# A change to a kernel

A Trainium2 kernel in Tile for eight cores. Each change is traced through the code before it is run; then its result is given, and at the end why.

## The inputs

From the reference program:

~~~python
kernel_name = 'mk_hybrid_d1_jaxref_r8_95f911'
~~~

The reference program's inputs, by name, type and shape, before any split over the cores:

~~~text
L0_attn_a_x: bfloat16 [2, 1024, 128]
L0_attn_a_W_kv_down: bfloat16 [128, 128]
L0_attn_a_W_k_up: bfloat16 [128, 128]
L0_attn_a_W_v_up: bfloat16 [128, 128]
L0_attn_a_W_q: bfloat16 [128, 128]
L0_attn_a_W_q_rope: bfloat16 [128, 32]
L0_attn_a_W_k_rope: bfloat16 [128, 32]
L0_attn_a_W_o: bfloat16 [128, 128]
L0_attn_b_qkv_weights: bfloat16 [128, 384]
L0_ffn_router_w: bfloat16 [8, 128]
L0_ffn_w1: bfloat16 [8, 128, 512]
L0_ffn_b1: bfloat16 [8, 512]
L0_ffn_w2: bfloat16 [8, 512, 128]
L0_ffn_b2: bfloat16 [8, 128]
~~~

## The kernel

This version passes the check below.

~~~python
import numpy as np
import ml_dtypes
from concourse import mybir
import concourse.bass as bass
BF = mybir.dt.bfloat16
F32 = mybir.dt.float32
AF = mybir.ActivationFunctionType
ALU = mybir.AluOpType
AX = mybir.AxisListType
EPS = 1e-5
CAP = 257
GROUPS = [list(range(8))]
def input_shard_spec():
    return {"L0_attn_a_x": ("core_a", None, None)}
def _bf(a):
    return np.ascontiguousarray(np.asarray(a, dtype=np.float32).astype(ml_dtypes.bfloat16))
def _constants():
    p = np.arange(128)
    ident = np.eye(128)
    s2 = np.zeros((128, 128))
    for a in range(2):
        for b in range(2):
            for r in range(32):
                s2[64 + 32 * a + r, 64 + 32 * b + r] = 1
    m127 = np.eye(128)
    m127[127, :] = -1
    m127[:, 127] = 0
    blk = (p[:, None] // 64 == p[None, :] // 64) * 1.0
    hma = np.where(p[:, None] < 64, (p[:, None] // 8 == np.arange(8)[None, :]), 1.0)
    hmb = (p[:, None] % 16 == np.arange(16)[None, :]) * 1.0
    cst = np.concatenate([ident, s2, m127, blk, hma, hmb], axis=1)
    inv = 1.0 / 10000.0 ** (np.arange(0, 32, 2, dtype=np.float32) / 32)
    inv = inv.astype(np.float32)
    f = np.concatenate([inv, inv])
    def table(t, head):
        ang = (t.astype(np.float32)[None, :] * f[:, None]).astype(np.float32)
        return np.concatenate([np.full((64, len(t)), head), np.cos(ang), np.sin(ang)], axis=0)
    kt = table(np.arange(1024), 1.0)
    m = np.arange(256)
    per_core = []
    for c in range(4):
        t = 128 * (m // 32) + 4 * (m % 32) + c
        mask = (p[:, None] <= 4 * np.arange(32)[None, :] + c) * 1.0
        pick = (p[:, None] < 16) * (p[:, None] % 8 == 2 * c + p[None, :] // 64) * 1.0
        own = (p[:, None] == 4 * np.arange(32)[None, :] + c) * 1.0
        per_core.append(np.concatenate([table(t, 0.0), mask, pick, own], axis=1))
    j = p % 64
    q = 1.0 / 64
    cf = np.stack([j * q, j * q**2 - q, -q + 0 * j, j * q**3 - q**2, -q**2 + 0 * j,
                   (p < 64) * q**3, (p >= 64) * q**3, (p == 0) * 1.0, (p == 64) * 1.0,
                   np.full(128, EPS), np.full(128, -0.5)] + [np.full(128, -0.5)] * 5, axis=1)
    return _bf(cst), _bf(kt), _bf(np.stack(per_core)), np.ascontiguousarray(cf.astype(np.float32))
def kernel(tc, ins, outs):
    nc = tc.nc
    x = ins["L0_attn_a_x"]
    out = outs[0]
    cst_np, kt_np, pc_np, cf_np = _constants()
    cst_d = nc.inline_tensor(cst_np, name="cst")
    kt_d = nc.inline_tensor(kt_np, name="ktab")
    pc_d = nc.inline_tensor(pc_np, name="percore")
    cf_d = nc.inline_tensor(cf_np, name="cf")
    pid = nc.partition_id()
    c = pid % 4
    r0 = (pid // 4) * 4
    with tc.sbuf_pool(name="sb", bufs=1) as sb, \
            tc.sbuf_pool(name="wk", bufs=2) as wk, \
            tc.psum_pool(name="big", bufs=6) as big, \
            tc.psum_pool(name="sm", bufs=2) as sm, \
            tc.manual_schedule():
        def t(shape, dt, name):
            return sb.tile(shape, dt, name=name)
        def w(shape, dt, name, bufs=2):
            return wk.tile(shape, dt, name=name, bufs=bufs)
        def ps(shape, dt=F32):
            return sm.tile(shape, dt, name="ps")
        def psbig(shape, dt=F32):
            return big.tile(shape, dt, name="pb")
        early = [True]
        def ph(shape, dt=F32):
            return psbig(shape, dt) if early[0] else ps(shape, dt)
        V, A, P, PE = nc.vector, nc.scalar, nc.gpsimd, nc.tensor
        xb = t([128, 8, 128], BF, "xb")
        xv = x[0].rearrange("(a p) d -> p a d", p=128)
        cst = t([128, 536], BF, "cst_s")
        wd = t([128, 128], BF, "wd")
        fr = t([128, 320], BF, "fr")
        wq = t([128, 160], BF, "wq")
        kt = t([128, 1024], BF, "kt")
        pc = t([128, 448], BF, "pc")
        cf = t([128, 16], F32, "cf")
        nc.sync.dma_start(out=xb[:, 0:4, :], in_=xv[:, 0:4, :])
        A.dma_start(out=wd[:], in_=ins["L0_attn_a_W_kv_down"][:, :])
        A.dma_start(out=cst[:], in_=cst_d[:, :])
        zer = t([128, 512], BF, "zer")
        V.memset(zer[:], 0.0)
        epst = t([128, 1], F32, "epst")
        V.memset(epst[:], EPS)
        dum = t([128, 1], F32, "dum")
        P.dma_start(out=wq[:, 0:128], in_=ins["L0_attn_a_W_q"][:, :])
        P.dma_start(out=wq[:, 128:160], in_=ins["L0_attn_a_W_q_rope"][:, :])
        A.dma_start(out=fr[:, 0:128], in_=ins["L0_attn_a_W_k_up"][:, :])
        A.activation(out=dum[:], in_=epst[:], func=AF.Sqrt)
        A.dma_start(out=fr[:, 128:160], in_=ins["L0_attn_a_W_k_rope"][:, :])
        A.dma_start(out=fr[:, 192:320], in_=ins["L0_attn_a_W_v_up"][:, :])
        nc.sync.dma_start(out=xb[:, 4:8, :], in_=xv[:, 4:8, :])
        nc.sync.dma_start(out=pc[:], in_=pc_d[bass.ds(c, 1), :, :].rearrange("o p f -> p (o f)"))
        nc.sync.dma_start(out=kt[:, 0:512], in_=kt_d[:, 0:512])
        nc.sync.dma_start(out=kt[:, 512:1024], in_=kt_d[:, 512:1024])
        nc.sync.dma_start(out=cf[:], in_=cf_d[:, :])
        wo = t([128, 128], BF, "wo")
        nc.sync.dma_start(out=wo[:], in_=ins["L0_attn_a_W_o"][:, :])
        rw = t([8, 128], BF, "rw")
        nc.sync.dma_start(out=rw[:], in_=ins["L0_ffn_router_w"][:, :])
        w1 = t([128, 8, 512], BF, "w1")
        w1b = t([127, 8, 512], BF, "w1b")
        w1d = ins["L0_ffn_w1"]
        nc.sync.dma_start(out=w1[0:127, :, :], in_=w1d[:, 0:127, :].rearrange("e d h -> d e h"))
        nc.sync.dma_start(out=w1[127:128, :, :], in_=ins["L0_ffn_b1"][:, :].unsqueeze(0))
        nc.sync.dma_start(out=w1b[:], in_=w1d[:, 127:128, :].rearrange("e o h -> o e h").broadcast_to([127, 8, 512]))
        wqkv = t([128, 384], BF, "wqkv")
        nc.sync.dma_start(out=wqkv[:], in_=ins["L0_attn_b_qkv_weights"][:, :])
        w2 = t([128, 8, 4, 128], BF, "w2")
        nc.sync.dma_start(out=w2[:], in_=ins["L0_ffn_w2"][:, :, :].rearrange("e (k p) d -> p e k d", k=4))
        b2 = t([1, 8, 128], BF, "b2")
        nc.sync.dma_start(out=b2[:], in_=ins["L0_ffn_b2"][:, :].unsqueeze(0))
        ident, s2, m127, blk = (cst[:, 128 * i:128 * i + 128] for i in range(4))
        hmas, hmbs = cst[:, 512:520], cst[:, 520:536]
        mask, pick, own = pc[:, 256:288], pc[0:16, 288:416], pc[:, 416:448]
        wqa = t([128, 2, 128], BF, "wqa")
        wqr = t([128, 128], BF, "wqr")
        P.memset(wqa[:], 0.0)
        P.memset(wqr[:], 0.0)
        va = t([128, 8, 16, 9], BF, "va")
        P.memset(va[:, :, :, 8:9], 1.0)
        hma = t([128, 8, 128], BF, "hma")
        hmb = t([128, 16, 128], BF, "hmb")
        ones = t([128, 128], BF, "ones")
        onesf = t([128, 128], F32, "onesf")
        pt = [t([128, 4, 16, 128], BF, "pt0"), t([128, 8, 16, 128], BF, "pt1")]
        zf = [t([128, 128], BF, f"zf{i}") for i in range(2)]
        nh = t([128, 4], F32, "nh")
        V.memset(nh[:], -0.5)
        def rstd(mv, n, name):
            ve = w([128, n], F32, "ve" + name)
            V.tensor_scalar_add(ve[:], mv[:, :, 1], EPS)
            r = w([128, n], F32, "rs" + name)
            P.tensor_tensor(r[:], ve[:], nh[:, 0:n], ALU.pow)
            return r
        def stats(srcs, name):
            n = len(srcs)
            st = w([128, n, 6], F32, "st" + name)
            mv = w([128, n, 2], F32, "mv" + name)
            for a, s in enumerate(srcs):
                V.bn_stats(st[:, a, :], s)
            for a in range(n):
                V.bn_aggr(mv[:, a, :], st[:, a, :])
            return mv
        warm = psbig([128, 512])
        def fill(n, dst=None):
            for _ in range(n):
                PE.matmul((warm if dst is None else dst)[:], lhsT=zer[:, 0:128], rhs=zer[:], start=True, stop=True)
        fill(6)
        tp = ps([128, 128], BF)
        PE.transpose(tp[:], wd[:], ident)
        wdT = t([128, 128], BF, "wdT")
        A.copy(wdT[:], tp[:])
        P.tensor_copy(wqr[:, 64:96], wq[:, 128:160])
        P.tensor_copy(wqr[:, 112:128], wq[:, 128:144])
        P.tensor_copy(wqa[:, :, 0:64], wq[:, 0:128].rearrange("p (g f) -> p g f", g=2))
        P.tensor_copy(hma[:], hmas.unsqueeze(2).broadcast_to([128, 8, 128]))
        V.tensor_scalar_mul(wqr[:, 96:112], wq[:, 144:160], -1.0)
        mv0 = stats([xb[:, a, :] for a in range(4)], "x0")
        sd = w([128, 4], F32, "sd")
        A.activation(out=sd[:], in_=mv0[:, :, 1], func=AF.Sqrt, bias=epst[:])
        r0_ = w([128, 4], F32, "r0_")
        V.reciprocal(r0_[:], sd[:])
        P.tensor_scalar_mul(fr[:, 160:176], fr[:, 144:160], -1.0)
        P.tensor_copy(fr[:, 176:192], fr[:, 128:144])
        A.activation(out=dum[:], in_=sd[:, 0:1], func=AF.Exp)
        fill(5)
        fp = ps([128, 320])
        PE.matmul(fp[:], lhsT=wdT[:], rhs=fr[:], start=True, stop=True)
        wka = t([128, 2, 128], BF, "wka")
        wva = t([128, 128], BF, "wva")
        A.copy(wka[:, :, 0:64], fp[:, 0:128].rearrange("p (g f) -> p g f", g=2))
        A.copy(wka[:, :, 64:128], fp[:, 128:192].unsqueeze(1).broadcast_to([128, 2, 64]))
        A.copy(wva[:], fp[:, 192:320])
        ztA = t([128, 1024], BF, "ztA")
        ka = t([128, 2, 1024], BF, "ka")
        zo = t([128, 2, 128], BF, "zo")
        qa = [t([128, 2, 8, 128], BF, f"qa{i}") for i in range(2)]
        zz = [t([128, 4, 128], BF, f"zz{q}") for q in range(2)]
        def z_norm(q, mv, r, a, eng):
            eng.tensor_scalar(zz[q][:, a, :], xb[:, 4 * q + a, :], mv[:, a, 0:1], r[:, a:a + 1], ALU.subtract, ALU.mult)
        def own_z(hf, eng_copy):
            tz = ph([128, 128])
            for i in range(4):
                PE.matmul(tz[:, 32 * i:32 * i + 32], lhsT=zz[hf][:, i, :], rhs=own, start=(i == 0), stop=(i == 3), skip_group_check=True)
            eng_copy(zo[:, hf, :], tz[:])
        def q_proj(hf):
            qp = ps([128, 128])
            PE.matmul(qp[:], lhsT=wqr[:], rhs=zo[:, hf, :], start=True, stop=True)
            pr = w([128, 128], BF, "pr")
            V.tensor_mul(pr[:], qp[:], pc[:, 128 * hf:128 * hf + 128])
            return pr
        def q_sum(hf, pr, eng_copy):
            qp2 = ps([128, 2, 128])
            for g in range(2):
                PE.matmul(qp2[:, g, :], lhsT=wqa[:, g, :], rhs=zo[:, hf, :], start=(g == 0), stop=False, skip_group_check=True)
            for g in range(2):
                PE.matmul(qp2[:, g, :], lhsT=s2, rhs=pr[:], start=False, stop=True, skip_group_check=True)
            qb = w([128, 2, 128], BF, "qb")
            eng_copy(qb[:], qp2[:])
            return qb
        def q_expand(hf, qb, u, g=None):
            for gg in (range(2) if g is None else (g,)):
                V.tensor_mul(qa[hf][:, gg, :, 64 * u:64 * u + 64], qb[:, gg, 64 * u:64 * u + 64].unsqueeze(1).broadcast_to([128, 8, 64]), hma[:, :, 0:64])
        def k_first():
            kp = ph([128, 2, 128])
            for g in range(2):
                PE.matmul(kp[:, g, :], lhsT=wka[:, g, :], rhs=ztA[:, 0:128], start=True, stop=True)
            V.tensor_mul(ka[:, :, 0:128], kp[:], kt[:, 0:128].unsqueeze(1).broadcast_to([128, 2, 128]))
        def k_rest(g):
            kp = ph([128, 384])
            PE.matmul(kp[:], lhsT=wka[:, g, :], rhs=ztA[:, 128:512], start=True, stop=True)
            V.tensor_mul(ka[:, g, 128:512], kp[:], kt[:, 128:512])
        def z_trans(q, eng_copy):
            tz = ps([128, 4, 128], BF)
            for a in range(4):
                PE.transpose(tz[:, a, :], zz[q][:, a, :], ident)
            eng_copy(ztA[:, 512 * q:512 * q + 512], tz[:].rearrange("p a f -> p (a f)"))
        def k_proj(q, g):
            kp = ph([128, 512])
            PE.matmul(kp[:], lhsT=wka[:, g, :], rhs=ztA[:, 512 * q:512 * q + 512], start=True, stop=True)
            V.tensor_mul(ka[:, g, 512 * q:512 * q + 512], kp[:], kt[:, 512 * q:512 * q + 512])
        def v_proj(q, eng_copy):
            vp = ph([128, 4, 128])
            for a in range(4):
                J = 4 * q + a
                PE.matmul(vp[:, a, :], lhsT=ztA[:, 128 * J:128 * J + 128], rhs=wva[:], start=True, stop=True)
            eng_copy(va[:, 4 * q:4 * q + 4, :, 0:8], vp[:].rearrange("p a (h f) -> p a h f", h=16))
        def drain(*gens):
            live = list(gens)
            while live:
                live = [g for g in live if next(g, StopIteration) is not StopIteration]
        fill(3)
        for a in range(4):
            z_norm(0, mv0, r0_, a, V)
        z_trans(0, A.copy)
        own_z(0, A.copy)
        mv1 = stats([xb[:, 4 + a, :] for a in range(4)], "x1")
        r1_ = rstd(mv1, 4, "x")
        fill(1)
        pr = q_proj(0)
        fill(1)
        qb = q_sum(0, pr, A.copy)
        fill(1)
        k_first()
        fill(3)
        q_expand(0, qb, 0)
        q_expand(0, qb, 1)
        for a in range(4):
            z_norm(1, mv1, r1_, a, V)
        k_rest(0)
        def pool_fills():
            for J, n in ((1, 32), (2, 64), (3, 96)):
                P.memset(pt[0][:, J, :, 0:n], 0.0)
            P.memset(ones[:], 1.0)
            P.memset(onesf[:], 1.0)
            for J, n in ((1, 32), (2, 64), (3, 96)):
                P.memset(pt[1][:, J + 4, :, 0:n], 0.0)
            for i in range(2):
                P.memset(zf[i][:, 127:128], 1.0)
        pool_fills()
        wqb = t([128, 128], BF, "wqb")
        wkb = t([128, 8, 2, 32], BF, "wkb")
        def pool_late():
            P.tensor_copy(hmb[:], hmbs.unsqueeze(2).broadcast_to([128, 16, 128]))
            P.tensor_copy(wqb[:].rearrange("d (b h) -> d b h", b=8), wqkv[:, 0:128].rearrange("d (h b) -> d b h", b=8))
            P.memset(wkb[:], 0.0)
            for par in range(2):
                P.tensor_copy(wkb[:, :, par, 16 * par:16 * par + 16], wqkv[:, 128:256].rearrange("d (h j) -> d j h", j=8))
        early[0] = False
        class Attn:
            def __init__(self, k_lhsT, q_rhs, scale, pre=None):
                self.k, self.q, self.scale, self.pre = k_lhsT, q_rhs, scale, pre
                self.units = []
                for hf in range(2):
                    b = 4 * hf
                    tri = [("p", b, 0), ("p", b, 2), ("p", b + 1, 2), ("s", b + 1, b + 3), ("p", b + 2, 2)]
                    full = [("p", J, il) for J in range(b) for il in (0, 2)]
                    done = [[], [b], [], [b + 1], [b + 2, b + 3]] + [[J] if il else [] for _, J, il in full]
                    for (kind, J, o), d in zip(tri + full, done):
                        if kind == "p":
                            msk = [(J, o)] if J == b + o else []
                            self.units.append((hf, ("p", J, o, 0), [], []))
                            self.units.append((hf, ("p", J, o, 1), msk, d))
                        else:
                            self.units.append((hf, ("s", J, J - b, 0), [(J, J - b)], []))
                            self.units.append((hf, ("s", o, o - b, 0), [(o, o - b)], d))
                self.acc = [None, None]
                self.bank = [None, None]
                self.n = [0, 0]
            def front(self, idx):
                hf, (kind, J, o, g), _, _ = self.units[idx]
                P_ = pt[hf]
                if kind == "p":
                    s = psbig([128, 8, 64])
                    PE.matmul(s[:], lhsT=self.k(g, J), rhs=self.q(hf, g, 32 * o, 64), start=True, stop=True)
                    A.activation(out=P_[:, J, 8 * g:8 * g + 8, 32 * o:32 * o + 64], in_=s[:], func=AF.Exp, scale=self.scale)
                else:
                    s = psbig([128, 16, 32])
                    for g in range(2):
                        PE.matmul(s[:, 8 * g:8 * g + 8, :], lhsT=self.k(g, J), rhs=self.q(hf, g, 32 * o, 32), start=True, stop=True)
                    A.activation(out=P_[:, J, :, 32 * o:32 * o + 32], in_=s[:], func=AF.Exp, scale=self.scale)
            def domask(self, idx):
                hf, _, msk, _ = self.units[idx]
                for JJ, il in msk:
                    sl = pt[hf][:, JJ, :, 32 * il:32 * il + 32]
                    V.tensor_mul(sl, sl, mask.unsqueeze(1).broadcast_to([128, 16, 32]))
            def back(self, idx):
                hf, _, _, dn = self.units[idx]
                nJ = 4 if hf == 0 else 8
                for J in dn:
                    if self.acc[hf] is None:
                        self.bank[hf] = ph([128, 512])
                        self.acc[hf] = self.bank[hf][:, 0:144].rearrange("p (h f) -> p h f", h=16)
                    acc = self.acc[hf]
                    first = self.n[hf] == 0
                    self.n[hf] += 1
                    for h in range(16):
                        PE.matmul(acc[:, h, :], lhsT=pt[hf][:, J, h, :], rhs=va[:, J, h, :], start=(first and h == 0), stop=(self.n[hf] == nJ), skip_group_check=True)
                return self.n[hf] == nJ and dn
            def run(self, sides, post):
                N = len(self.units)
                self.av = 0
                for idx in range(N):
                    self.front(idx)
                    if idx > 1:
                        self.domask(idx - 2)
                    if idx % 2:
                        sides[:] = [g for g in sides if next(g, StopIteration) is not StopIteration]
                    lag = 6 if idx < 20 else 4 if idx < 28 else 3
                    while self.av <= idx - lag:
                        if self.back(self.av):
                            sides.append(post(0))
                        self.av += 1
                for idx in range(N - 2, N):
                    self.domask(idx)
                drain(*sides)
        rT = t([128, 8], BF, "rT")
        xr = [t([128, 128], F32, f"xr{i}") for i in range(2)]
        def router_weights():
            tpr = ps([128, 8], BF)
            PE.transpose(tpr[:], rw[:], ident[0:8, 0:8])
            rT0 = t([128, 8], BF, "rT0")
            V.tensor_copy(rT0[:], tpr[:])
            yield
            rp2 = ps([128, 8])
            PE.matmul(rp2[:], lhsT=m127, rhs=rT0[:], start=True, stop=True)
            V.tensor_scalar_mul(rT[:], rp2[:], 0.5)
            yield
        def w1_prep():
            for e in range(8):
                V.tensor_sub(w1[0:127, e], w1[0:127, e], w1b[:, e])
                yield
        class Moe:
            def __init__(self, tag):
                self.tag = tag
                self.zT = [None, None]
                self.sc = t([128, 2, 8], F32, "sc" + tag)
                self.SCT = [t([16, 8, 128], BF, f"SCT{tag}{i}") for i in range(2)]
                self.s0 = t([128, 512], F32, "s0" + tag)
                self.y = [None, None]
                self.bc = [None, None]
            def front(self, hf, src):
                mv = stats([src[:]], "m")
                r = rstd(mv, 1, "m")
                yield
                V.tensor_scalar(zf[hf][:, 0:127], src[:, 0:127], mv[:, 0, 0:1], r[:, 0:1], ALU.subtract, ALU.mult)
                yield
                tz = ps([128, 128], BF)
                PE.transpose(tz[:], zf[hf][:], ident)
                self.zT[hf] = w([128, 128], BF, "zT")
                V.tensor_copy(self.zT[hf][:], tz[:])
                yield
                lp = ps([128, 8])
                PE.matmul(lp[:], lhsT=self.zT[hf][:], rhs=rT[:], start=True, stop=True)
                nm = w([128, 1], F32, "nm")
                V.tensor_reduce(nm[:], lp[:], axis=AX.X, op=ALU.max, negate=True)
                th = w([128, 8], F32, "th")
                A.activation(out=th[:], in_=lp[:], func=AF.Tanh, bias=nm[:])
                yield
                V.tensor_scalar(th[:], th[:], -1.0, 1.0, ALU.mult, ALU.add)
                V.reciprocal(th[:], th[:])
                ex = w([128, 8], F32, "ex")
                sm_ = w([128, 1], F32, "sm_")
                e2 = w([128, 8], F32, "e2")
                V.tensor_scalar(e2[:], th[:], 2.0, -8.0, ALU.mult, ALU.add, accum_out=sm_[:])
                V.tensor_scalar(ex[:], th[:], 2.0, -1.0, ALU.mult, ALU.add)
                V.reciprocal(sm_[:], sm_[:])
                hl = w([128, 16], BF, "hl")
                V.tensor_scalar_mul(hl[:, 0:8], ex[:], sm_[:, 0:1])
                V.scalar_tensor_tensor(hl[:, 8:16], ex[:], sm_[:, 0:1], hl[:, 0:8], ALU.mult, ALU.subtract)
                yield
                tl = ps([16, 128], BF)
                PE.transpose(tl[:], hl[:], ident)
                hT = w([16, 128], BF, "hT")
                V.tensor_copy(hT[:], tl[:])
                with tc.collective(replica_groups=GROUPS, shared_outs=[self.SCT[hf][:]], sems=1) as cc:
                    inc = cc.remote_dma_broadcast_einops(self.SCT[hf][:], hT[:], remote_sem=cc.sems[0], repeat="R p f -> S p R f")
                    cc.wait_inc(cc.sems[0], inc, acquire=[self.SCT[hf][:]])
                V.tensor_add(self.sc[:, hf, :], hl[:, 0:8], hl[:, 8:16])
                yield
            def spread(self, hf):
                if hf == 0:
                    yield
                    yield
                bc = ps([128, 4, 128])
                PE.matmul(bc[:], lhsT=pick, rhs=self.SCT[hf][:, bass.ds(r0, 4), :], start=True, stop=True)
                if hf == 0:
                    V.tensor_copy(self.s0[:], bc[:].rearrange("p a f -> p (a f)"))
                self.bc[hf] = bc
                yield
            def search(self):
                q = 1.0 / 64
                junk = w([128, 512], BF, "junk")
                junka = w([128, 512], BF, "junka")
                cand = cf[:, 0:1]
                lo = late = None
                for rnd in range(3):
                    cd = w([128, 1], F32, "cd")
                    ca = w([128, 1], F32, "ca")
                    V.tensor_scalar(junk[:], self.s0[:], cand, None, ALU.is_ge, ALU.add, accum_out=cd[:])
                    A.activation(out=junka[:], in_=self.bc[1][:].rearrange("p a f -> p (a f)"), func=AF.Sign, scale=-1.0, bias=cand, accum_out=ca[:])
                    if late is not None:
                        late()
                    yield
                    ind = w([128, 1], BF if rnd < 2 else F32, f"ind{rnd // 2}")
                    V.scalar_tensor_tensor(ind[:], cd[:], 2.0, ca[:], ALU.mult, ALU.is_gt)
                    nn = ps([128, 2])
                    if rnd < 2:
                        PE.matmul(nn[:, 0:1], lhsT=blk, rhs=ind[:], start=True, stop=True)
                        base, dec = (cf[:, 1:2], cf[:, 2:3]) if rnd == 0 else (None, None)
                        cn = w([128, 1], F32, "cn")
                        if rnd == 0:
                            V.tensor_scalar(cn[:], nn[:, 0:1], q, cf[:, 1:2], ALU.mult, ALU.add)
                            lo = w([128, 2], F32, "lo1")
                            rl = w([128, 2], F32, "rl")
                            V.tensor_scalar(lo[:, 0:1], nn[:, 0:1], q, cf[:, 2:3], ALU.mult, ALU.add)
                            def late():
                                V.tensor_add(lo[:, 1:2], lo[:, 0:1], cf[:, 3:4])
                                V.tensor_scalar_mul(rl[:], cf[:, 7:9], lo[:, 0:1])
                        else:
                            V.tensor_scalar(cn[:], nn[:, 0:1], q * q, lo[:, 1:2], ALU.mult, ALU.add)
                            lo2 = w([128, 1], F32, "lo2")
                            V.tensor_scalar(lo2[:], nn[:, 0:1], q * q, -q * q - q ** 3, ALU.mult, ALU.add)
                            lp2 = w([128, 2], F32, "lp2")
                            def late():
                                V.scalar_tensor_tensor(lp2[:], cf[:, 7:9], lo2[:, 0:1], rl[:], ALU.mult, ALU.add)
                        cand = cn[:, 0:1]
                        yield
                    else:
                        m2 = w([128, 2], BF, "m2")
                        PE.matmul(nn[:], lhsT=onesf[:], rhs=lp2[:], start=True, stop=False)
                        V.tensor_scalar_mul(m2[:], cf[:, 5:7], ind[:, 0:1])
                        PE.matmul(nn[:], lhsT=ones[:], rhs=m2[:], start=False, stop=True)
                        tr = w([128, 2], F32, "tr")
                        V.tensor_copy(tr[:], nn[:])
                        yield
                TH = w([128, 8, 2], F32, "TH")
                with tc.collective(replica_groups=GROUPS, shared_outs=[TH[:]], sems=1) as cc:
                    inc = cc.remote_dma_broadcast_einops(TH[:], tr[:], remote_sem=cc.sems[0], repeat="R p f -> S p R f")
                    cc.wait_inc(cc.sems[0], inc, acquire=[TH[:]])
                self.gate = w([128, 2, 8], F32, "gate")
                thv = TH[:, bass.ds(r0, 4), :].rearrange("p r e -> p (r e)")
                V.tensor_tensor(self.gate[:], self.sc[:], thv.unsqueeze(1).broadcast_to([128, 2, 8]), ALU.is_ge)
                V.tensor_mul(self.gate[:], self.gate[:], self.sc[:])
                yield
            def ffn(self, hf):
                gs = {}
                self.y[hf] = [None, None]
                def first(e):
                    h = psbig([128, 4, 128])
                    for k in range(4):
                        PE.matmul(h[:, k, :], lhsT=w1[:, e, 128 * k:128 * k + 128], rhs=self.zT[hf][:], start=True, stop=True)
                    gs[e] = w([128, 4, 128], BF, "g", bufs=4)
                    A.activation(out=gs[e][:], in_=h[:], func=AF.Gelu)
                def second(e):
                    q = e // 4
                    if self.y[hf][q] is None:
                        self.y[hf][q] = psbig([128, 4, 128])
                        PE.matmul(self.y[hf][q][:], lhsT=ones[0:1, :], rhs=b2[:, 4 * q:4 * q + 4, :], start=True, stop=False, skip_group_check=True)
                    for k in range(4):
                        PE.matmul(self.y[hf][q][:, e % 4, :], lhsT=gs[e][:, k, :], rhs=w2[:, e, k, :], start=False, stop=(e % 4 == 3 and k == 3), skip_group_check=True)
                for e in range(8):
                    first(e)
                    if e > 1:
                        second(e - 2)
                    if e:
                        yield
                second(6)
                yield
                second(7)
                yield
            def combine(self, outs2):
                tms = [w([128, 8, 128], BF, "tm") for _ in range(2)]
                for hf in range(2):
                    for e in range(5, 8):
                        A.activation(out=tms[hf][:, e, :], in_=self.y[hf][1][:, e - 4, :], func=AF.Copy, scale=self.gate[:, hf, e:e + 1])
                for hf in range(2):
                    V.tensor_mul(tms[hf][:, 0:4, :], self.y[hf][0][:], self.gate[:, hf, 0:4].unsqueeze(2).broadcast_to([128, 4, 128]))
                    V.tensor_scalar_mul(tms[hf][:, 4, :], self.y[hf][1][:, 0, :], self.gate[:, hf, 4:5])
                for hf in range(2):
                    sm2 = ps([128, 128])
                    for e in range(8):
                        PE.matmul(sm2[:], lhsT=ident, rhs=tms[hf][:, e, :], start=(e == 0), stop=(e == 7))
                    V.tensor_add(outs2[hf], xr[hf][:], sm2[:])
        def layer(att, sides, normalize, tag, fillers):
            moe = Moe(tag)
            def post(hf):
                acc = att.acc[hf]
                rec = w([128, 16], F32, "rec")
                V.reciprocal(rec[:], acc[:, :, 8])
                yield from normalize(hf, acc, rec, moe)
                if hf == 0:
                    yield from moe.spread(0)
            att.run(sides, post)
            f0 = moe.ffn(0)
            next(f0)
            for k in range(att.av, len(att.units)):
                att.back(k)
            p1 = post(1)
            f1 = moe.ffn(1)
            ff = [f0, f1]
            def more():
                for f in ff:
                    if next(f, StopIteration) is not StopIteration:
                        return
            for n in fillers:
                next(p1, None)
                for _ in range(n):
                    more()
            drain(p1)
            more()
            drain(moe.spread(1))
            se = moe.search()
            for _ in range(3):
                next(se)
                more()
                next(se)
            drain(f0, f1)
            A.activation(out=dum[:], in_=epst[:], func=AF.Exp)
            drain(se)
            return moe
        SCA = 1.0 / float(np.sqrt(40.0))
        attA = Attn(lambda g, J: ka[:, g, 128 * J:128 * J + 128], lambda hf, g, lo_, n: qa[hf][:, g, :, lo_:lo_ + n], SCA)
        def normA(hf, acc, rec, moe):
            ob = w([128, 16, 8], BF, "ob")
            V.tensor_mul(ob[:], acc[:, :, 0:8], rec[:].unsqueeze(2).broadcast_to([128, 16, 8]))
            yield
            to = ps([128, 128], BF)
            PE.transpose(to[:], ob[:].rearrange("p h f -> p (h f)"), ident)
            oT = w([128, 128], BF, "oT")
            V.tensor_copy(oT[:], to[:])
            yield
            x1 = ps([128, 128])
            for i in range(4):
                PE.matmul(x1[32 * i:32 * i + 32, :], lhsT=own, rhs=xb[:, 4 * hf + i, :], start=True, stop=False, skip_group_check=True)
            PE.matmul(x1[:], lhsT=oT[:], rhs=wo[:], start=False, stop=True, skip_group_check=True)
            V.tensor_copy(xr[hf][:], x1[:])
            yield from moe.front(hf, xr[hf])
        def startup_rest():
            k_rest(1)
            v_proj(0, A.copy)
            z_trans(1, A.copy)
            own_z(1, V.tensor_copy)
            yield
            pr1 = q_proj(1)
            k_proj(1, 0)
            yield
            qb1 = q_sum(1, pr1, V.tensor_copy)
            k_proj(1, 1)
            yield
            q_expand(1, qb1, 0)
            v_proj(1, A.copy)
            yield
            q_expand(1, qb1, 1)
            yield
            yield from router_weights()
            pool_late()
            yield from w1_prep()
        moeA = layer(attA, [startup_rest()], normA, "a", (1, 1, 2, 2, 1, 1, 2, 1))
        zbt = t([128, 2, 128], BF, "zbt")
        qB = [t([128, 16, 128], BF, f"qB{i}") for i in range(2)]
        zB = t([128, 1024], BF, "zB")
        zall = t([128, 8, 256], BF, "zall")
        def to_b():
            moeA.combine([xr[0][:], xr[1][:]])
            mv = stats([xr[0][:], xr[1][:]], "b")
            wt = psbig([128, 512])
            fill(5, wt)
            r = rstd(mv, 2, "b")
            zb = w([128, 2, 128], BF, "zb")
            tz = ps([128, 2, 128], BF)
            for hf in range(2):
                V.tensor_scalar(zb[:, hf, :], xr[hf][:], mv[:, hf, 0:1], r[:, hf:hf + 1], ALU.subtract, ALU.mult)
                PE.transpose(tz[:, hf, :], zb[:, hf, :], ident)
            V.tensor_copy(zbt[:], tz[:])
            q_b(0)
            fill(6, wt)
            with tc.collective(replica_groups=GROUPS, shared_outs=[zall[:]], sems=1) as cc:
                inc = cc.remote_dma_broadcast_einops(zall[:], zbt[:].rearrange("p a f -> p (a f)"), remote_sem=cc.sems[0], repeat="R p f -> S p R f")
                cc.wait_inc(cc.sems[0], inc, acquire=[zall[:]])
        def q_b(hf):
            qp = ps([128, 128])
            PE.matmul(qp[:], lhsT=wqb[:], rhs=zbt[:, hf, :], start=True, stop=True)
            qb = w([128, 128], BF, "qbB")
            A.copy(qb[:], qp[:])
            V.tensor_mul(qB[hf][:], qb[:].unsqueeze(1).broadcast_to([128, 16, 128]), hmb[:])
        to_b()
        zsel = t([128, 4, 256], BF, "zsel")
        V.tensor_copy(zsel[:], zall[:, bass.ds(r0, 4), :])
        P.tensor_copy(zB[:].rearrange("d (m c) -> d c m", c=4), zsel[:])
        zh = zsel[:].rearrange("d c (j u) -> d c u j", u=2)
        kB = t([128, 8, 128], BF, "kB")
        def k_b(J, eng_copy):
            kp = ps([128, 128])
            for b in range(8):
                PE.matmul(kp[32 * (b // 2):32 * (b // 2) + 32, :], lhsT=wkb[:, J, b % 2, :], rhs=zh[:, b % 4, b // 4, :], start=(b % 2 == 0), stop=(b % 2 == 1), skip_group_check=True)
            eng_copy(kB[:, J, :], kp[:])
        def v_b(q, eng_copy):
            vp = ps([128, 4, 128])
            for a in range(4):
                J = 4 * q + a
                PE.matmul(vp[:, a, :], lhsT=zB[:, 128 * J:128 * J + 128], rhs=wqkv[:, 256:384], start=True, stop=True)
            eng_copy(va[:, 4 * q:4 * q + 4, :, 0:8], vp[:].rearrange("p a (h f) -> p a h f", h=16))
        def rest_b():
            k_b(1, V.tensor_copy)
            yield
            v_b(0, V.tensor_copy)
            yield
            k_b(2, V.tensor_copy)
            k_b(3, V.tensor_copy)
            yield
            q_b1()
            k_b(4, V.tensor_copy)
            yield
            k_b(5, V.tensor_copy)
            k_b(6, V.tensor_copy)
            yield
            k_b(7, V.tensor_copy)
            v_b(1, V.tensor_copy)
            yield
        def q_b1():
            qp = ps([128, 128])
            PE.matmul(qp[:], lhsT=wqb[:], rhs=zbt[:, 1, :], start=True, stop=True)
            qb = w([128, 128], BF, "qbB")
            V.tensor_copy(qb[:], qp[:])
            V.tensor_mul(qB[1][:], qb[:].unsqueeze(1).broadcast_to([128, 16, 128]), hmb[:])
        k_b(0, A.copy)
        SCB = 1.0 / float(np.sqrt(8.0))
        attB = Attn(lambda g, J: kB[:, J, :], lambda hf, g, lo_, n: qB[hf][:, 8 * g:8 * g + 8, lo_:lo_ + n], SCB)
        def normB(hf, acc, rec, moe):
            of = w([128, 16, 8], F32, "of")
            V.tensor_mul(of[:], acc[:, :, 0:8], rec[:].unsqueeze(2).broadcast_to([128, 16, 8]))
            V.tensor_add(xr[hf][:], xr[hf][:], of[:].rearrange("p h f -> p (h f)"))
            yield from moe.front(hf, xr[hf])
        moeB = layer(attB, [rest_b()], normB, "b", (3, 1, 2, 2, 2, 1))
        fo = t([128, 2, 128], BF, "fo")
        moeB.combine([fo[:, 0, :], fo[:, 1, :]])
        fin = t([128, 8, 256], BF, "fin")
        with tc.collective(replica_groups=GROUPS, shared_outs=[fin[:]], sems=1) as cc:
            inc = cc.remote_dma_broadcast_einops(fin[:], fo[:].rearrange("p a f -> p (a f)"), remote_sem=cc.sems[0], repeat="R p f -> S p R f")
            cc.wait_inc(cc.sems[0], inc, acquire=[fin[:]])
        for hf in range(2):
            for b in range(2):
                dst = out[b, 512 * hf:512 * hf + 512, :].rearrange("(p c) d -> p c d", c=4)
                (nc.sync, nc.scalar)[b].dma_start(out=dst, in_=fin[:, 4 * b:4 * b + 4, 128 * hf:128 * hf + 128])
~~~

## The check

Each version is built for the chip and then run in the instruction-level simulator with its race detector on. The run must end, and the outputs must be finite and agree with the reference within bounds. A version can fail by a data race, a semaphore race, a deadlock, NaN or inf, wrong values, a read of memory that it has not written, or a refusal by the build. The simulator fills memory that was never written with NaN and refuses most reads of bytes that still belong to an earlier tile. Tile gives a tile its slot at its first write; tiles of one tag take their slots in the order in which the code first writes them, while other ready work may be reordered; a deadlock over slots is found when the kernel is built. The race detector takes semaphore waits and drains, with what follows from them, as order. Queue order serves between TensorE's matmuls and transposes, except in the row-tile case below; on another engine it does not order a compute instruction's write after an earlier compute instruction's read, whatever the distance. It also counts as data races, when nothing orders them, two engines on one PSUM bank and 32-partition quadrant, reads included; two matmuls from different row tiles of one tiling mode into one bank and quadrant; and two Pool instructions in which different Q7 cores both read or both write the same 16 partitions, the cores being counted from each operand's start partition. A wait on an engine's compute instruction covers its earlier compute instructions. Most reads of SBUF or PSUM bytes last written under another tensor's name are refused, padding included.

## Change 1, to the kernel above

~~~diff
--- before.py
+++ after.py
@@ -37,9 +37,10 @@
         return np.concatenate([np.full((64, len(t)), head), np.cos(ang), np.sin(ang)], axis=0)
     kt = table(np.arange(1024), 1.0)
     m = np.arange(256)
-    per_core = []
+    per_core, causal = [], []
     for c in range(4):
         t = 128 * (m // 32) + 4 * (m % 32) + c
+        causal.append(np.concatenate([(np.arange(1024)[None, :] <= t[128 * a:128 * a + 128][:, None]) * 1.0 for a in range(2)], axis=1))
         mask = (p[:, None] <= 4 * np.arange(32)[None, :] + c) * 1.0
         pick = (p[:, None] < 16) * (p[:, None] % 8 == 2 * c + p[None, :] // 64) * 1.0
         own = (p[:, None] == 4 * np.arange(32)[None, :] + c) * 1.0
@@ -49,15 +50,16 @@
     cf = np.stack([j * q, j * q**2 - q, -q + 0 * j, j * q**3 - q**2, -q**2 + 0 * j,
                    (p < 64) * q**3, (p >= 64) * q**3, (p == 0) * 1.0, (p == 64) * 1.0,
                    np.full(128, EPS), np.full(128, -0.5)] + [np.full(128, -0.5)] * 5, axis=1)
-    return _bf(cst), _bf(kt), _bf(np.stack(per_core)), np.ascontiguousarray(cf.astype(np.float32))
+    return _bf(cst), _bf(kt), _bf(np.stack(per_core)), _bf(np.stack(causal)), np.ascontiguousarray(cf.astype(np.float32))
 def kernel(tc, ins, outs):
     nc = tc.nc
     x = ins["L0_attn_a_x"]
     out = outs[0]
-    cst_np, kt_np, pc_np, cf_np = _constants()
+    cst_np, kt_np, pc_np, ca_np, cf_np = _constants()
     cst_d = nc.inline_tensor(cst_np, name="cst")
     kt_d = nc.inline_tensor(kt_np, name="ktab")
     pc_d = nc.inline_tensor(pc_np, name="percore")
+    ca_d = nc.inline_tensor(ca_np, name="causal")
     cf_d = nc.inline_tensor(cf_np, name="cf")
     pid = nc.partition_id()
     c = pid % 4
@@ -119,6 +121,8 @@
         nc.sync.dma_start(out=w1b[:], in_=w1d[:, 127:128, :].rearrange("e o h -> o e h").broadcast_to([127, 8, 512]))
         wqkv = t([128, 384], BF, "wqkv")
         nc.sync.dma_start(out=wqkv[:], in_=ins["L0_attn_b_qkv_weights"][:, :])
+        tril = t([128, 2, 1024], BF, "tril")
+        nc.sync.dma_start(out=tril[:], in_=ca_d[bass.ds(c, 1), :, :].rearrange("o p (a f) -> p (o a) f", a=2))
         w2 = t([128, 8, 4, 128], BF, "w2")
         nc.sync.dma_start(out=w2[:], in_=ins["L0_ffn_w2"][:, :, :].rearrange("e (k p) d -> p e k d", k=4))
         b2 = t([1, 8, 128], BF, "b2")
@@ -350,6 +354,7 @@
                 drain(*sides)
         rT = t([128, 8], BF, "rT")
         xr = [t([128, 128], F32, f"xr{i}") for i in range(2)]
+        x2 = [t([128, 128], F32, f"x2{i}") for i in range(2)]
         def router_weights():
             tpr = ps([128, 8], BF)
             PE.transpose(tpr[:], rw[:], ident[0:8, 0:8])
@@ -364,6 +369,50 @@
             for e in range(8):
                 V.tensor_sub(w1[0:127, e], w1[0:127, e], w1b[:, e])
                 yield
+        base_e = t([128, 1], F32, "base_e")
+        V.memset(base_e[:], float(np.e))
+        fl = t([1, 4], mybir.dt.int32, "fl")
+        GE = (mybir.EngineType.PE, mybir.EngineType.DVE, mybir.EngineType.Pool, mybir.EngineType.SP, mybir.EngineType.Activation)
+        def guard_start(acc, slot):
+            ok = w([128, 16], F32, "ok")
+            V.tensor_scalar(ok[:], acc[:, :, 8], 1e-15, None, ALU.is_ge)
+            okb = w([128, 16], BF, "okb")
+            V.scalar_tensor_tensor(okb[:], acc[:, :, 8], 1e25, ok[:], ALU.is_le, ALU.mult)
+            return okb
+        def guard_count(okb, slot):
+            cn = ps([128, 16])
+            PE.matmul(cn[:], lhsT=ones[:], rhs=okb[:], start=True, stop=True)
+            cs = w([1, 1], F32, "cs")
+            V.tensor_reduce(cs[:], cn[0:1, :], axis=AX.X, op=ALU.add)
+            V.tensor_scalar(fl[0:1, slot:slot + 1], cs[:], 2047.5, None, ALU.is_lt)
+        fb_s = t([128, 1024], F32, "fb_s")
+        fb_n = t([128, 1024], F32, "fb_n")
+        fb_p = t([128, 1024], BF, "fb_p")
+        fb_t = t([128, 8, 128], BF, "fb_t")
+        fb_m = t([128, 4], F32, "fb_m")
+        def safe_attention(bank, hf, q_of, k_of, nheads, v_of, ob_of, scale, neg):
+            n = 4 + 4 * hf
+            L = 128 * n
+            with tc.For_i(0, nheads, iteration_sync="staggered") as h:
+                for u in range(n // 4):
+                    cols = slice(512 * u, 512 * u + 512)
+                    PE.matmul(bank[:], lhsT=q_of(h), rhs=k_of(cols), start=True, stop=True)
+                    V.scalar_tensor_tensor(fb_s[:, cols], bank[:], scale, tril[:, hf, cols], ALU.mult, ALU.mult)
+                    V.tensor_scalar(fb_n[:, cols], tril[:, hf, cols], neg, -neg, ALU.mult, ALU.add)
+                    V.tensor_add(fb_s[:, cols], fb_s[:, cols], fb_n[:, cols])
+                V.tensor_reduce(fb_m[:, 0:1], fb_s[:, 0:L], axis=AX.X, op=ALU.max)
+                V.tensor_scalar(fb_s[:, 0:L], fb_s[:, 0:L], fb_m[:, 0:1], -200.0, ALU.subtract, ALU.max)
+                P.tensor_tensor(fb_n[:, 0:L], base_e[:].broadcast_to([128, L]), fb_s[:, 0:L], ALU.pow)
+                V.tensor_copy(fb_p[:, 0:L], fb_n[:, 0:L])
+                V.tensor_reduce(fb_m[:, 1:2], fb_p[:, 0:L], axis=AX.X, op=ALU.add)
+                V.reciprocal(fb_m[:, 2:3], fb_m[:, 1:2])
+                for u in range(n // 4):
+                    for J in range(4):
+                        PE.matmul(bank[:, 128 * J:128 * J + 128], lhsT=fb_p[:, 128 * (4 * u + J):128 * (4 * u + J) + 128], rhs=ident, start=True, stop=True)
+                    V.tensor_copy(fb_t[:, 4 * u:4 * u + 4], bank[:].rearrange("p (j q) -> p j q", j=4))
+                for J in range(n):
+                    PE.matmul(bank[:, 0:8], lhsT=fb_t[:, J, :], rhs=v_of(J, h), start=(J == 0), stop=(J == n - 1))
+                V.tensor_scalar_mul(ob_of(h), bank[:, 0:8], fb_m[:, 2:3])
         class Moe:
             def __init__(self, tag):
                 self.tag = tag
@@ -373,11 +422,21 @@
                 self.s0 = t([128, 512], F32, "s0" + tag)
                 self.y = [None, None]
                 self.bc = [None, None]
-            def front(self, hf, src):
-                mv = stats([src[:]], "m")
-                r = rstd(mv, 1, "m")
-                yield
-                V.tensor_scalar(zf[hf][:, 0:127], src[:, 0:127], mv[:, 0, 0:1], r[:, 0:1], ALU.subtract, ALU.mult)
+            def norm1(self, hf, src, tag="m"):
+                self.mv = stats([src[:]], tag)
+                self.r = rstd(self.mv, 1, tag)
+            def norm2(self, hf, src):
+                V.tensor_scalar(zf[hf][:, 0:127], src[:, 0:127], self.mv[:, 0, 0:1], self.r[:, 0:1], ALU.subtract, ALU.mult)
+            def front(self, hf, src, slot, okb, fallback):
+                guard_count(okb, slot)
+                self.norm1(hf, src)
+                yield
+                self.norm2(hf, src)
+                flag = nc.values_load(fl[0:1, slot:slot + 1], engines=GE, min_val=0, max_val=1)
+                with tc.If(flag > 0, preferred_fallthrough_block=False):
+                    fallback()
+                    self.norm1(hf, src, "f")
+                    self.norm2(hf, src)
                 yield
                 tz = ps([128, 128], BF)
                 PE.transpose(tz[:], zf[hf][:], ident)
@@ -522,7 +581,8 @@
                 acc = att.acc[hf]
                 rec = w([128, 16], F32, "rec")
                 V.reciprocal(rec[:], acc[:, :, 8])
-                yield from normalize(hf, acc, rec, moe)
+                okb = guard_start(acc, hf)
+                yield from normalize(hf, acc, rec, moe, okb)
                 if hf == 0:
                     yield from moe.spread(0)
             att.run(sides, post)
@@ -555,21 +615,35 @@
             return moe
         SCA = 1.0 / float(np.sqrt(40.0))
         attA = Attn(lambda g, J: ka[:, g, 128 * J:128 * J + 128], lambda hf, g, lo_, n: qa[hf][:, g, :, lo_:lo_ + n], SCA)
-        def normA(hf, acc, rec, moe):
+        def normA(hf, acc, rec, moe, okb):
             ob = w([128, 16, 8], BF, "ob")
             V.tensor_mul(ob[:], acc[:, :, 0:8], rec[:].unsqueeze(2).broadcast_to([128, 16, 8]))
             yield
-            to = ps([128, 128], BF)
-            PE.transpose(to[:], ob[:].rearrange("p h f -> p (h f)"), ident)
             oT = w([128, 128], BF, "oT")
-            V.tensor_copy(oT[:], to[:])
-            yield
-            x1 = ps([128, 128])
-            for i in range(4):
-                PE.matmul(x1[32 * i:32 * i + 32, :], lhsT=own, rhs=xb[:, 4 * hf + i, :], start=True, stop=False, skip_group_check=True)
-            PE.matmul(x1[:], lhsT=oT[:], rhs=wo[:], start=False, stop=True, skip_group_check=True)
-            V.tensor_copy(xr[hf][:], x1[:])
-            yield from moe.front(hf, xr[hf])
+            def turn():
+                to = ps([128, 128], BF)
+                PE.transpose(to[:], ob[:].rearrange("p h f -> p (h f)"), ident)
+                V.tensor_copy(oT[:], to[:])
+            def project(x1):
+                for i in range(4):
+                    PE.matmul(x1[32 * i:32 * i + 32, :], lhsT=own, rhs=xb[:, 4 * hf + i, :], start=True, stop=False, skip_group_check=True)
+                PE.matmul(x1, lhsT=oT[:], rhs=wo[:], start=False, stop=True, skip_group_check=True)
+                V.tensor_copy(xr[hf][:], x1)
+            def fallback():
+                bank = psbig([128, 512])
+                for g in range(2):
+                    safe_attention(
+                        bank, hf, lambda h: qa[hf][:, g, bass.ds(h, 1), :].rearrange("p o q -> p (o q)"),
+                        lambda cols: ka[:, g, cols], 8,
+                        lambda J, h: va[:, J, bass.ds(h + 8 * g, 1), 0:8].rearrange("p o f -> p (o f)"),
+                        lambda h: ob[:, bass.ds(h + 8 * g, 1), :].rearrange("p o f -> p (o f)"), SCA, 1e30)
+                PE.matmul(bank[:, 0:128], lhsT=ob[:].rearrange("p h f -> p (h f)"), rhs=ident, start=True, stop=True)
+                V.tensor_copy(oT[:], bank[:, 0:128])
+                project(bank[:, 128:256])
+            turn()
+            yield
+            project(ps([128, 128])[:])
+            yield from moe.front(hf, xr[hf], hf, okb, fallback)
         def startup_rest():
             k_rest(1)
             v_proj(0, A.copy)
@@ -596,15 +670,15 @@
         zB = t([128, 1024], BF, "zB")
         zall = t([128, 8, 256], BF, "zall")
         def to_b():
-            moeA.combine([xr[0][:], xr[1][:]])
-            mv = stats([xr[0][:], xr[1][:]], "b")
+            moeA.combine([x2[0][:], x2[1][:]])
+            mv = stats([x2[0][:], x2[1][:]], "b")
             wt = psbig([128, 512])
             fill(5, wt)
             r = rstd(mv, 2, "b")
             zb = w([128, 2, 128], BF, "zb")
             tz = ps([128, 2, 128], BF)
             for hf in range(2):
-                V.tensor_scalar(zb[:, hf, :], xr[hf][:], mv[:, hf, 0:1], r[:, hf:hf + 1], ALU.subtract, ALU.mult)
+                V.tensor_scalar(zb[:, hf, :], x2[hf][:], mv[:, hf, 0:1], r[:, hf:hf + 1], ALU.subtract, ALU.mult)
                 PE.transpose(tz[:, hf, :], zb[:, hf, :], ident)
             V.tensor_copy(zbt[:], tz[:])
             q_b(0)
@@ -661,11 +735,20 @@
         k_b(0, A.copy)
         SCB = 1.0 / float(np.sqrt(8.0))
         attB = Attn(lambda g, J: kB[:, J, :], lambda hf, g, lo_, n: qB[hf][:, 8 * g:8 * g + 8, lo_:lo_ + n], SCB)
-        def normB(hf, acc, rec, moe):
+        def normB(hf, acc, rec, moe, okb):
             of = w([128, 16, 8], F32, "of")
             V.tensor_mul(of[:], acc[:, :, 0:8], rec[:].unsqueeze(2).broadcast_to([128, 16, 8]))
-            V.tensor_add(xr[hf][:], xr[hf][:], of[:].rearrange("p h f -> p (h f)"))
-            yield from moe.front(hf, xr[hf])
+            def add():
+                V.tensor_add(xr[hf][:], x2[hf][:], of[:].rearrange("p h f -> p (h f)"))
+            def fallback():
+                safe_attention(
+                    psbig([128, 512]), hf, lambda h: qB[hf][:, bass.ds(h, 1), :].rearrange("p o q -> p (o q)"),
+                    lambda cols: kB[:].rearrange("p j f -> p (j f)")[:, cols], 16,
+                    lambda J, h: va[:, J, bass.ds(h, 1), 0:8].rearrange("p o f -> p (o f)"),
+                    lambda h: of[:, bass.ds(h, 1), :].rearrange("p o f -> p (o f)"), SCB, 1e9)
+                add()
+            add()
+            yield from moe.front(hf, xr[hf], 2 + hf, okb, fallback)
         moeB = layer(attB, [rest_b()], normB, "b", (3, 1, 2, 2, 2, 1))
         fo = t([128, 2, 128], BF, "fo")
         moeB.combine([fo[:, 0, :], fo[:, 1, :]])
~~~

### Trace

1. The diff in order.
   - `_constants` returns one more array, `causal`, stacked to [4, 128, 2048]. The kernel unpacks five values and declares `ca_d`.
   - `tril` [128, 2, 1024] BF is loaded on SP, before `w2`.
   - `x2` is two [128, 128] F32 tiles.
   - `base_e`, `fl` [1, 4] int32, `guard_start`, `guard_count`, five `fb_*` tiles and `safe_attention` are added.
   - `Moe.front` is split into `norm1` and `norm2`, with a count, a register load and a `tc.If`.
   - `post` calls `guard_start`. `normA` and `normB` gain closures and a `fallback`.
   - `to_b` works on `x2`, and `normB` writes `xr = x2 + of`.
   - Pool tags: `ps` gains `cn`, `pb` gains the fallback bank, and `wk` gains ok, okb, cs and the "f" tags.

2. The constant. Each causal entry is two [128, 1024] blocks joined on axis 1, giving [128, 2048]; four stack to [4, 128, 2048]. `"o p (a f) -> p (o a) f", a=2` on a one-row slice gives [128, 2, 1024], the shape of `tril`. The row order `t[128*a:...]` is that of `pc`. Only the fallback reads it.

3. Space. `tril` is 4096 bytes per partition, `x2` 1024, `fb_s` and `fb_n` 4096 each, `fb_p` and `fb_t` 2048 each: about 17.5 KB. The largest old tiles are pt 49152, w1, w1b and w2 24576, qa and qB 16384, and the two Moe objects about 12400. With the rest, `sb` is near 152 KB and `wk` near 20 KB. The new sum is around 190 KB, against the roughly 208 KiB that the Trainium skill's SBUF page gives as usable on trn2. It is not near the limit.

4. Is the flag zero on ordinary data? `ok` is 1 where the denominator is at least 1e-15. `okb` multiplies that by `is_le 1e25`. `ones` transposed times `okb` gives 128 in each of 16 columns when all are good. `V.tensor_reduce(cs[:], cn[0:1, :], ...)` gives 2048, exact in fp32. `is_lt 2047.5` gives 0 in int32. A 1 appears only if a row leaves those bounds, and the parent computes with the same unshifted exponentials. The drawn values are not printed; a denominator outside such wide bounds is unlikely in a version that already agrees.

5. Operand legality of the guard. `acc[:, :, 8]` is PSUM and `ok` is SBUF, so `scalar_tensor_tensor` has one PSUM tensor input, as the PSUM page requires. `okb` and `ones` are both BF for the matmul. `ones` is filled by `pool_fills()` before `layer` starts. The `fl` slot is written by V before `values_load` of the same slot: 0 and 1 in A, 2 and 3 in B. No unwritten slot is read.

6. Does `cn` break the two `ps` slots? During `post(0)`, `acc[0]` is last read by `guard_start` and the `ob` multiply, both before the first yield. `acc[1]` then holds one slot for a long time. Through the other pass `to`, `x1`, `cn`, `tz`, `lp`, `tl` and `bc`. `x1` is copied before `cn` is written, and `cn` is reduced inside `guard_count`, before `tz`. The side generators finish each `ps` tile within a step. For `hf=1`, `bc[0]` has already been copied to `s0`. No cycle forms.

7. The `pb` slots. In `post(0)` the six slots hold only score tiles, each released by an `Exp` already issued. In `post(1)`, `y[0]` holds two, `h` tiles end at an issued `Gelu`, and `y[1]` may hold two more; the fallback bank makes five and leaves one. The fallback uses no `ps` tile. The slot wait never depends on code after the If.

8. Generator steps. Old `front`: stats, yield, scale, yield. New: count and `norm1`, yield, `norm2` and If, yield. `normA` still yields after `ob` and after `oT`. The `fillers` counts therefore align, so `f1` does not reach `zT[1]` earlier than before.

9. Shared state: could `self.mv` and `self.r` mix halves? `post(0)` is a side of `att.run`, which ends with `drain(*sides)`; `post(1)` starts later. Each `norm2` uses its own `norm1`. Inside the If the names are reassigned with tag "f", but nothing after the block reads them. Outside, `zf[hf]` and `xr[hf]` are always written by the unconditional path, so an untaken block leaves no unwritten data. `ob` and `oT` likewise.

10. `x2`. `moeA.combine` writes both halves as `xr + sm2`, and `stats` and `zb` read `x2`. In B, `add()` writes `xr = x2 + of` before `front` reads it, and `moeB.combine` reads that `xr`. The values equal the old in-place ones, and rerunning `add()` does not accumulate twice.

11. The block as built code. hf=0: n=4, L=512, one u trip; hf=1: n=8, L=1024, two trips. `fb_p` columns run to 128*(4+3)+128 = 1024, in bounds. The matmuls are BF with at most 512 fp32 columns. Pool's `pow` has both inputs in SBUF. All V inputs start at partition 0, so no quadrant difference arises in the staggered loop. In `scalar_tensor_tensor` only `bank` is PSUM. Head indices reach 7+8=15. If taken: the mask adds 0 or −neg, the maximum is subtracted, the floor is −200, and the sum divides. The result is ordinary softmax.

12. PSUM in the fallback. `bank[:, 0:128]` is copied to `oT` before `project(bank[:, 128:256])`, whose matmul needs `oT`. Start flags clear bits of the bank, not data. The four own matmuls write different quadrants from one row tile.

13. Synchronisation of If and loop. All five engines are named in `GE`, so every engine can evaluate the branch. Tile orders accesses and emits the semaphores. The builder's code for a staggered loop inside an If under `manual_schedule` is not printed, and the Trainium skill does not say how it lowers. Collectives open and close with `wait_inc` outside the block. No hand-made semaphore is added.

14. Weighing. No printed line shows a fault. The riskiest new access is the all-engine load of `fl` followed by the branch; the write by `V.tensor_scalar(fl[0:1, slot:slot + 1], ...)` in `guard_count` precedes it in every path. The remaining risk is the builder's handling of nested control flow: a refusal, a hang or a semaphore race. The forecast is a pass.

Verdict before the run: it passes the check (chance of passing: 73 in 100).

### Result

The version passed the check.

## Why change 1 passed

A near version deadlocked:

~~~text
concourse.bass_interp.DeadlockException: Deadlock detected!
Tile ps_689 (needed by I-608, BassTileConditionalBlock from kernel.py::438) is waiting for a slot of tag 'ps' (without tag= or offset=, a tile's tag is its name) of pool 'sm' (bufs=2); only 1 of that tag's slots is held (by ps_527), but this control-flow block can't start until as many are free as its body uses.
If the tiles on a line above must be live at the same time, raise bufs= for their tag or give some of them another tag.
Core 0, ins I-708, InstMatmult from kernel.py::336 deadlocked waiting for instruction I-608, BassTileConditionalBlock from kernel.py::438 to start in instruction I-708
[cut]
~~~

From that version to this one (the hunks that bear on the fault; 5 others are left out):

~~~diff
--- before.py
+++ after.py
@@ -627,22 +625,23 @@
                 PE.transpose(to[:], ob[:].rearrange("p h f -> p (h f)"), ident)
                 V.tensor_copy(oT[:], to[:])
-            def project():
-                x1 = ps([128, 128])
+            def project(x1):
                 for i in range(4):
                     PE.matmul(x1[32 * i:32 * i + 32, :], lhsT=own, rhs=xb[:, 4 * hf + i, :], start=True, stop=False, skip_group_check=True)
-                PE.matmul(x1[:], lhsT=oT[:], rhs=wo[:], start=False, stop=True, skip_group_check=True)
-                V.tensor_copy(xr[hf][:], x1[:])
+                PE.matmul(x1, lhsT=oT[:], rhs=wo[:], start=False, stop=True, skip_group_check=True)
+                V.tensor_copy(xr[hf][:], x1)
             def fallback():
+                bank = psbig([128, 512])
                 for g in range(2):
                     safe_attention(
-                        hf, lambda h: qa[hf][:, g, bass.ds(h, 1), :].rearrange("p o q -> p (o q)"),
+                        bank, hf, lambda h: qa[hf][:, g, bass.ds(h, 1), :].rearrange("p o q -> p (o q)"),
                         lambda cols: ka[:, g, cols], 8,
                         lambda J, h: va[:, J, bass.ds(h + 8 * g, 1), 0:8].rearrange("p o f -> p (o f)"),
                         lambda h: ob[:, bass.ds(h + 8 * g, 1), :].rearrange("p o f -> p (o f)"), SCA, 1e30)
-                turn()
-                project()
+                PE.matmul(bank[:, 0:128], lhsT=ob[:].rearrange("p h f -> p (h f)"), rhs=ident, start=True, stop=True)
+                V.tensor_copy(oT[:], bank[:, 0:128])
+                project(bank[:, 128:256])
             turn()
             yield
-            project()
+            project(ps([128, 128])[:])
             yield from moe.front(hf, xr[hf], hf, okb, fallback)
         def startup_rest():
~~~

The place where this could most easily have broken is the slots of tag `ps`, which has `bufs=2`. `front` for half 0 is stepped as a side of `att.run`, and the accumulator of half 1, taken by `self.bank[hf] = ph([128, 512])` with `early[0] = False`, can already hold one slot there while its matmuls are still to come.

The message states the rule: a control-flow block cannot start until as many slots are free as its body uses. In the near version the body called `turn()`, which takes `to = ps([128, 128], BF)`, and `project()`, which took `x1 = ps([128, 128])`, so two. One was held by `ps_527`, likely that accumulator. A later matmult, I-708, likely an accumulation in `back`, waited for block I-608, while I-608 needed both slots: a cycle.

Here the only PSUM tile that the body takes is `bank = psbig([128, 512])`, and `project(bank[:, 128:256])` and the matmul into `bank[:, 0:128]` replace the two `ps` tiles. At the block of half 0 the `pb` tiles are scores whose `Exp` comes earlier in the code. Tile found the deadlock while building, so that version gave no program. Nothing printed shows the taken branch run on a real overflow.

On a chip. No chip run of this version is shown, and a pass in the simulator leaves that open.

The trace in hindsight. Step 7 decided it: "The fallback uses no `ps` tile" is the true reason, though the rule that a block needs all its body's slots free at its start comes from the message, and the trace did not state it.

False in step 7: "`y[0]` holds two" and "`y[1]` may hold two more; the fallback bank makes five". Recounted, fillers 1, 1, 2 give four `more()` calls before the block in A, up to `second(3)`; fillers 3 in B give three, up to `second(2)`. Only `y[0][0]` is open, so with the bank two slots are held, not five. The step still closes.

Step 4 rests on drawn values that are not printed and step 13 on unseen lowering. The pass settles that the build accepts the loop inside the If and that no hang or semaphore race arose in the simulated run; it does not show that the fallback arm ran.

To carry over. When a change puts tile allocations inside a Tile `If`, count the slots of each tag that its body uses and add those that tiles needed after the block still hold at that point. If the sum, with a tile that is in both groups counted once, exceeds `bufs` and the written order is kept, as by `manual_schedule` here, the block cannot start.
